# Value projection regrouped into wide paired matmuls in PSUM, with a new add step on the vector engine and reordered attention steps on the tensor, scalar and vector engines

A Trainium2 kernel in raw Bass, reviewed for correctness before it was run.

## The reference

~~~python
import numpy as np
import jax
import jax.numpy as jnp
def _softmax(x, axis=-1):
    return jax.nn.softmax(x, axis=axis)
def _gelu(x):
    return jax.nn.gelu(x, approximate=True)
def _silu(x):
    return jax.nn.silu(x)
def _sigmoid(x):
    return jax.nn.sigmoid(x)
def _layernorm(x, axis=-1, eps=1e-05):
    m = jnp.mean(x, axis=axis, keepdims=True)
    v = jnp.var(x, axis=axis, keepdims=True)
    return (x - m) / jnp.sqrt(v + eps)
def _scatter_add(tgt, idx, src, axis=0):
    return tgt.at[idx].add(src)
def _segment_sum(src, seg, n):
    return jax.ops.segment_sum(src, seg, n)
kernel_name = 'mk_seq_postln_d1_jaxref_r8_5413f3'
def setup_inputs(seed: int=0):
    np.random.seed(seed)
    _w = jnp.asarray
    def _L0_attn_setup():
        import jax, jax.numpy as jnp
        import numpy as np
        DIM = 256
        HEADS = 16
        DIM_HEAD = 128
        INNER = HEADS * DIM_HEAD
        def rotate_half(x):
            x1, x2 = jnp.split(x, 2, axis=-1)
            return jnp.concatenate((-x2, x1), axis=-1)
        def rotary_pos(n, dim_head, dtype):
            inv_freq = 1.0 / 10000.0 ** (jnp.arange(0, dim_head, 2, dtype=jnp.float32) / dim_head)
            seq = jnp.arange(n, dtype=jnp.float32)
            freqs = jnp.einsum('i,j->ij', seq, inv_freq)
            return jnp.concatenate((freqs, freqs), axis=-1).astype(dtype)
        def apply_rotary(pos, t):
            return t * jnp.cos(pos) + rotate_half(t) * jnp.sin(pos)
        key = jax.random.key(seed)
        ks = jax.random.split(key, 9)
        s = 0.02
        return {'x': jax.random.normal(ks[0], (2, 256, DIM), dtype=jnp.float32), 'Wq': jax.random.normal(ks[1], (DIM, INNER), dtype=jnp.float32) * s, 'bq': jnp.zeros((INNER,), dtype=jnp.float32), 'Wk': jax.random.normal(ks[2], (DIM, INNER), dtype=jnp.float32) * s, 'bk': jnp.zeros((INNER,), dtype=jnp.float32), 'Wv': jax.random.normal(ks[3], (DIM, INNER), dtype=jnp.float32) * s, 'bv': jnp.zeros((INNER,), dtype=jnp.float32), 'Wo': jax.random.normal(ks[4], (INNER, DIM), dtype=jnp.float32) * s, 'bo': jnp.zeros((DIM,), dtype=jnp.float32)}
    _L0_attn_in = _L0_attn_setup()
    def _L0_ffn_setup():
        import jax, jax.numpy as jnp
        import numpy as np
        HIDDEN = 256
        INTER = 1024
        B, S = (4, 128)
        def _qmatmul(x, w_int8, scale):
            y = jnp.einsum('bsh,ho->bso', x, w_int8.astype(x.dtype))
            return y * scale
        key = jax.random.key(seed)
        ks = jax.random.split(key, 7)
        x = jax.random.normal(ks[0], (B, S, HIDDEN), dtype=jnp.float32)
        w_gate = jax.random.randint(ks[1], (HIDDEN, INTER), -128, 128, dtype=jnp.int32).astype(jnp.int8)
        w_up = jax.random.randint(ks[2], (HIDDEN, INTER), -128, 128, dtype=jnp.int32).astype(jnp.int8)
        w_down = jax.random.randint(ks[3], (INTER, HIDDEN), -128, 128, dtype=jnp.int32).astype(jnp.int8)
        s_gate = jax.random.uniform(ks[4], (INTER,), dtype=jnp.float32) * 0.02 + 0.001
        s_up = jax.random.uniform(ks[5], (INTER,), dtype=jnp.float32) * 0.02 + 0.001
        s_down = jax.random.uniform(ks[6], (HIDDEN,), dtype=jnp.float32) * 0.02 + 0.001
        return {'x': x, 'w_gate': w_gate, 'w_up': w_up, 'w_down': w_down, 's_gate': s_gate, 's_up': s_up, 's_down': s_down}
    _L0_ffn_in = _L0_ffn_setup()
    _d = {'L0_attn_x': _L0_attn_in['x'], 'L0_attn_Wq': _L0_attn_in['Wq'], 'L0_attn_bq': _L0_attn_in['bq'], 'L0_attn_Wk': _L0_attn_in['Wk'], 'L0_attn_bk': _L0_attn_in['bk'], 'L0_attn_Wv': _L0_attn_in['Wv'], 'L0_attn_bv': _L0_attn_in['bv'], 'L0_attn_Wo': _L0_attn_in['Wo'], 'L0_attn_bo': _L0_attn_in['bo'], 'L0_ffn_w_gate': _L0_ffn_in['w_gate'], 'L0_ffn_w_up': _L0_ffn_in['w_up'], 'L0_ffn_w_down': _L0_ffn_in['w_down'], 'L0_ffn_s_gate': _L0_ffn_in['s_gate'], 'L0_ffn_s_up': _L0_ffn_in['s_up'], 'L0_ffn_s_down': _L0_ffn_in['s_down']}
    _x0 = _d['L0_attn_x']
    _d['L0_attn_x'] = jax.random.normal(jax.random.fold_in(jax.random.key(seed), 1), (4, 1024, 256), dtype=_x0.dtype)
    del _x0
    return _d
def reference(L0_attn_x, L0_attn_Wq, L0_attn_bq, L0_attn_Wk, L0_attn_bk, L0_attn_Wv, L0_attn_bv, L0_attn_Wo, L0_attn_bo, L0_ffn_w_gate, L0_ffn_w_up, L0_ffn_w_down, L0_ffn_s_gate, L0_ffn_s_up, L0_ffn_s_down):
    def _L0_attn_ref(x, Wq, bq, Wk, bk, Wv, bv, Wo, bo):
        import jax, jax.numpy as jnp
        import numpy as np
        DIM = 256
        HEADS = 16
        DIM_HEAD = 128
        INNER = HEADS * DIM_HEAD
        def rotate_half(x):
            x1, x2 = jnp.split(x, 2, axis=-1)
            return jnp.concatenate((-x2, x1), axis=-1)
        def rotary_pos(n, dim_head, dtype):
            inv_freq = 1.0 / 10000.0 ** (jnp.arange(0, dim_head, 2, dtype=jnp.float32) / dim_head)
            seq = jnp.arange(n, dtype=jnp.float32)
            freqs = jnp.einsum('i,j->ij', seq, inv_freq)
            return jnp.concatenate((freqs, freqs), axis=-1).astype(dtype)
        def apply_rotary(pos, t):
            return t * jnp.cos(pos) + rotate_half(t) * jnp.sin(pos)
        b, n, _ = x.shape
        scale = DIM_HEAD ** (-0.5)
        def proj(W, bias):
            t = x @ W + bias
            return t.reshape(b, n, HEADS, DIM_HEAD).transpose(0, 2, 1, 3)
        q = proj(Wq, bq) * scale
        k = proj(Wk, bk)
        v = proj(Wv, bv)
        pos = rotary_pos(n, DIM_HEAD, x.dtype)
        q = apply_rotary(pos, q)
        k = apply_rotary(pos, k)
        sim = jnp.einsum('bhid,bhjd->bhij', q, k)
        causal = jnp.triu(jnp.ones((n, n), dtype=bool), k=1)
        sim = jnp.where(causal, -jnp.finfo(sim.dtype).max, sim)
        attn = jax.nn.softmax(sim, axis=-1)
        out = jnp.einsum('bhij,bhjd->bhid', attn, v)
        out = out.transpose(0, 2, 1, 3).reshape(b, n, INNER)
        return out @ Wo + bo
    def _L0_ffn_ref(x, w_gate, w_up, w_down, s_gate, s_up, s_down):
        import jax, jax.numpy as jnp
        import numpy as np
        HIDDEN = 256
        INTER = 1024
        B, S = (4, 128)
        def _qmatmul(x, w_int8, scale):
            y = jnp.einsum('bsh,ho->bso', x, w_int8.astype(x.dtype))
            return y * scale
        gate = jax.nn.silu(_qmatmul(x, w_gate, s_gate))
        up = _qmatmul(x, w_up, s_up)
        fuse = gate * up
        return _qmatmul(fuse, w_down, s_down)
    x = L0_attn_x
    x = _layernorm(x + _L0_attn_ref(x, L0_attn_Wq, L0_attn_bq, L0_attn_Wk, L0_attn_bk, L0_attn_Wv, L0_attn_bv, L0_attn_Wo, L0_attn_bo), axis=-1)
    x = _layernorm(x + _L0_ffn_ref(x, L0_ffn_w_gate, L0_ffn_w_up, L0_ffn_w_down, L0_ffn_s_gate, L0_ffn_s_up, L0_ffn_s_down), axis=-1)
    return x
_drawn_inputs = setup_inputs
def setup_inputs(seed=0):
    import zlib
    import numpy as np
    out = dict(_drawn_inputs(seed))
    spreads = {'L0_attn_bq': (0.0, 0.8),
     'L0_attn_bk': (0.0, 0.8),
     'L0_attn_bv': (0.0, 0.1),
     'L0_attn_bo': (0.0, 0.1)}
    factors = {'L0_attn_Wq': 8.0, 'L0_attn_Wk': 8.0}
    for name, (base, spread) in spreads.items():
        noise = np.random.default_rng([zlib.crc32(name.encode()), seed]).standard_normal(out[name].shape)
        drawn = base * np.exp(spread * noise) if base else spread * noise
        out[name] = jnp.asarray(drawn.astype(out[name].dtype))
    for name, factor in factors.items():
        out[name] = (out[name] * factor).astype(out[name].dtype)
    return out
~~~

## The kernel before

This version passed the check below.

Parts that the change does not touch are left out, as marked.

~~~python
import numpy as np
import concourse.bass as bass
from concourse import mybir
F32, F32R, BF16, I8 = mybir.dt.float32, mybir.dt.float32r, mybir.dt.bfloat16, mybir.dt.int8
ACT, ALU, AX = mybir.ActivationFunctionType, mybir.AluOpType, mybir.AxisListType
B, N, DIM = 4, 1024, 256
H, D = 16, 128
P = 128
KT = DIM // P
NT = N // P
GQ = 512
TPG = GQ // P
HEADS = B * H
PAIRS = HEADS // 2
INTER = 1024
JT = INTER // P
FG = B * N // GQ
SCALE = D ** -0.5
EPS = 1e-5
MASKED = -1e38
WQKV = 3 * KT * P
def layer(nc, x_rows, x_cols, w_heads, bias_qk, bias_v, wo_heads, bias_o, wg8, wu8, wd8, s_gate, s_up,
          s_down, rope_cos, rope_sin, ident_in, mask_in, out):
    def sb(name, shape, dt=F32):
        return nc.alloc_sbuf_tensor(name, shape, dt)
    def pb(name, cols):
        return nc.alloc_psum_tensor(name, [P, cols], F32)
    def sem(name):
        return nc.alloc_semaphore(name)
    w_split = nc.dram_tensor("w_split", (H, P, 2 * WQKV), F32).ap()
    wo_split = nc.dram_tensor("wo_split", (H // 2, P, 4 * DIM), F32).ap()
    x_split = nc.dram_tensor("x_split", (B, P, 2 * KT * N), F32).ap()
    recip_d = nc.dram_tensor("recip_d", (2, GQ), F32).ap()
    xT = [sb(f"xT{s}", [P, 2, KT, N], F32R) for s in "AB"]
    W = [sb(f"W{s}", [P, 3, 2, KT, P], F32R) for s in "AB"]
    WO = sb("WO", [P, 2, 2, DIM], F32R)
    QK = [sb(f"QK{s}", [P, 2, 2, N], F32R) for s in "AB"]
    V = [sb(f"V{s}", [P, 2, NT, P], F32R) for s in "AB"]
    OT = [sb(f"OT{s}", [P, 2, N], F32R) for s in "AB"]
    prob_at = [[P * sum(TPG * g + z + 1 for z in range(i)) for i in range(TPG + 1)] for g in range(2)]
    prob = [sb(f"prob{g}", [P, prob_at[g][TPG]]) for g in range(2)]
    PT = sb("PT", [P, 2, 2, GQ], F32R)
    resid = sb("resid", [P, B * NT, DIM])
    cos_t = sb("cos_t", [P, N])
    sin_t = sb("sin_t", [P, N])
    proj = sb("proj", [P, 2, GQ])
    swap = sb("swap", [P, 2, GQ])
    rot = sb("rot", [P, 4, GQ])
    norm_o = sb("norm_o", [P, 2, GQ])
    recip_b = sb("recip_b", [P, 2, GQ])
    ident = sb("ident", [P, P])
    ident_b = sb("ident_b", [P, P], BF16)
    mask_b = sb("mask_b", [P, P], BF16)
    bqk = sb("bqk", [P, 2, H])
    bias_m = sb("bias_m", [P, 2, 2])
    bv_t = sb("bv_t", [P, H])
    neg_max = sb("neg_max", [P, NT])
    row_sum = sb("row_sum", [P, NT])
    recip = sb("recip", [P, 2, TPG])
    w8, w32 = (prob[1][:, 0:3 * KT * INTER // 4].bitcast(t).rearrange("p (w n) -> p w n", w=3)
               for t in (I8, mybir.dt.int32))
    sg_t = sb("sg_t", [P, 2, JT])
    bo_b = sb("bo_b", [P, DIM])
    sd_b = sb("sd_b", [P, DIM])
    stats = sb("stats", [P, 6])
    mv = sb("mv", [P, 2, TPG, 2])
    var_eps = sb("var_eps", [P, 2, TPG])
    rstd = sb("rstd", [P, 2, TPG])
    minus_half = sb("minus_half", [P, TPG])
    S = [pb("S0", N), pb("S1", N)]
    TP = [pb("TP0", GQ), pb("TP1", GQ)]
    O = pb("O", GQ)
    PJ = pb("PJ", GQ)
    consts_in, split_out, resid_in = (sem(n) for n in ("consts_in", "split_out", "resid_in"))
    raw_in = [sem("raw_in0"), sem("raw_in1")]
    pro_hi, pro_lo, bv_used, pro_m = (sem(n) for n in ("pro_hi", "pro_lo", "bv_used", "pro_m"))
    W_in = [sem("WA_in"), sem("WB_in")]
    xT_in = [sem("xTA_in"), sem("xTB_in")]
    WO_in = sem("WO_in")
    scored, transposed, attended, chunked, v_made, wo_made = (
        sem(n) for n in ("scored", "transposed", "attended", "chunked", "v_made", "wo_made"))
    exped, pt_hi, chunk_sb, rot_hi, v_hi, o_hi = (
        sem(n) for n in ("exped", "pt_hi", "chunk_sb", "rot_hi", "v_hi", "o_hi"))
    maxed, pt_lo, cos_done, rot_done, v_lo, o_norm, recip_ok, added = (
        sem(n) for n in ("maxed", "pt_lo", "cos_done", "rot_done", "v_lo", "o_norm", "recip_ok", "added"))
    bias_at = sem("bias_at")
    sin_done, rot_lo, o_lo = (sem(n) for n in ("sin_done", "rot_lo", "o_lo"))
    swapped = [sem("swapped0"), sem("swapped1")]
    recip_out = sem("recip_out")
    recip_in = [sem("recip_in0"), sem("recip_in1")]
    def n_scored(n, s):
        return 8 * n + (s + 1)
    def n_step(n, k):
        return 12 * n + (k + 1 - 8)
    def n_four(m, c):
        return 4 * m + (c + 1)
    def n_group(n, g):
        return 2 * n + (g + 1)
    def n_made(n, i):
        return 2 * (n - 2) + (i + 1)
    def n_added(n, i):
        return 2 * (n - 2) + (4 + i + 1)
    def wait(e, s, value):
        if not (isinstance(value, int) and value <= 0):
            e.wait_ge(s, value)
    def timelines(e, run):
        run(-1, 1, False, False, True, False)
        run(0, 0, True, False, True, False)
        run(1, 1, True, True, True, False)
        with e.Fori(1, PAIRS - 1) as it:
            run(it * 2, 0, True, True, True, True)
            run(it * 2 + 1, 1, True, True, True, True)
        run(HEADS - 2, 0, True, True, True, True)
        run(HEADS - 1, 1, True, True, False, True)
        run(HEADS, 0, False, True, False, True)
    def output_of(n, par, s, out_proj):
        if not out_proj:
            return None
        if par == 0:
            slots = {2: 0, 3: 1, 6: 2, 7: 3} if isinstance(n, int) and n == HEADS else {2: 0, 3: 1}
        else:
            slots = {1: 2, 2: 3}
        return (n - par, slots[s]) if s in slots else None
    def output_bank(s):
        return S[(s + 1) % 2][:, GQ:]
    def step(k):
        g, j = (1, k) if k < 8 else (0, k - 8)
        return g, j, max(0, j - TPG * g) * P
    pieces = [("x", (b, t)) for b in range(B) for t in range(KT)] + [("w", h) for h in range(H)] \
        + [("wo", q) for q in range(H // 2)]
    raw_cols = {"x": N, "w": WQKV, "wo": 2 * DIM}
# ... lines 132 to 154 left out
    with nc.Block() as block:
        @block.sync
        def _(sp):
# ... lines 158 to 178 left out
            sp.dma_start(xT[0][:, :, :, :].bitcast(F32).rearrange("p a t n -> p (a t n)"),
                         x_split[0]).then_inc(xT_in[0], 16)
            def run(n, par, own, prev, project, out_proj, next_x=None):
                for s in range(8):
                    if project and s < 4:
                        m, c = n + 1, s
                        wait(sp, chunk_sb, n_four(m, c))
                        for lo, hi in ((0, D // 2), (D // 2, 0)):
                            sp.dma_start(swap[lo:lo + D // 2, c % 2, :],
# ... lines 188 to 192 left out
                    if s == 0 and next_x is not None:
                        b, x = next_x
                        wait(sp, v_made, n_four(n, 3))
                        sp.dma_start(x[:, :, :, :].bitcast(F32).rearrange("p a t n -> p (a t n)"),
                                     x_split[bass.ds(b, 1), :, :].rearrange("b p n -> (b p) n")
                                     ).then_inc(xT_in[1 if par == 0 else 0], 16)
            def reciprocals(n, g, out_part):
                if out_part:
                    wait(sp, recip_ok, n_group(n, g))
                    sp.dma_start(recip_d[g].rearrange("(p t) -> p t", p=P), recip[:, g, :]
                                 ).then_inc(recip_out, 16)
# ... lines 204 to 234 left out
        def _(pool):
            def run(n, par, own, prev, project, out_proj):
                m = n + 1
                for s in range(8):
# ... lines 239 to 250 left out
                    if project and 3 <= s < 7:
                        c = s - 3
                        wait(pool, rot_hi, n_four(m, c))
                        half = slice((c // 2) * GQ, (c // 2 + 1) * GQ)
                        q = QK[1 - par]
# ... lines 256 to 277 left out
            with pool.Fori(1, FG - 1) as g:
                gates(g, True)
            gates(FG - 1, False)
        @block.scalar
        def _(act):
            copy = lambda o, i: nc.scalar.activation(o, i, ACT.Copy)
            for i in range(len(pieces) + 1):
                if i < len(pieces):
# ... lines 286 to 291 left out
                if i >= 1:
                    wait(act, raw_in[(i - 1) % 2], 16 * ((i - 1) // 2 + 1))
                    wait(act, split_out, 16 * (i - 2))
                    hi, lo, raw = split_views(i - 1)
                    copy(hi, raw).then_inc(pro_hi, 1)
            act.wait_ge(bv_used, H // 2)
            act.wait_ge(split_out, 16 * len(pieces))
            act.dma_start(W[0][:, :, :, :, :].bitcast(F32).rearrange("p q a t c -> p (q a t c)"),
                          w_split[0]).then_inc(W_in[0], 16)
            wait(act, pro_m, 2)
            def run(n, par, own, prev, project, out_proj):
                m, nxt = n + 1, 1 - par
                if project:
                    at = slice(m % H, m % H + 1) if isinstance(m, int) else bass.ds(m & (H - 1), 1)
                    nc.scalar.copy(bias_m[:, nxt, :], bqk[:, :, at].rearrange("p b h -> p (b h)")
                                   ).then_inc(bias_at, 1)
                    wait(act, bias_at, m + 1)
                for s in range(8):
                    if s < 4:
                        if own:
                            softmax(n, s)
                        if project:
                            chunk_out(m, nxt, s)
                        if prev:
                            probs_hi(n, 2 * s)
                    elif project:
                        v = s - 4
                        wait(act, v_made, n_four(m, v))
                        wait(act, attended, n_step(n, 7))
                        copy(V[nxt][:, 0, 2 * v:2 * v + 2, :].rearrange("p t d -> p (t d)"),
                             PJ[:, 0:2 * P]).then_inc(v_hi, 1)
                    if own and s >= 4:
                        softmax(n, s)
                    if prev and s in (0, 4):
                        g = s // 4
                        o = slice(g * GQ, (g + 1) * GQ)
                        wait(act, o_norm, n_group(n - 1, g))
                        if not isinstance(n, int) or n > 2:
                            wait(act, added, n_added(n, -1) if par == 0 else n_added(n - 1, 2 * g + 1))
                        copy(OT[nxt][:, 0, o], norm_o[:, g, :]).then_inc(o_hi, 1)
                    if project and 3 <= s < 7:
                        c = s - 3
                        half = slice((c // 2) * GQ, (c // 2 + 1) * GQ)
                        wait(act, rot_done, n_four(m, c))
                        copy(QK[nxt][:, c % 2, 0, half], rot[:, c, :]).then_inc(rot_hi, 1)
                    if s < 4 and prev:
                        probs_hi(n, 2 * s + 1)
                    if s >= 4 and own:
                        probs_hi(n, s + 4)
                    if s == 0 and n_has(n, project):
                        wait(act, v_made, n_four(n, 3))
                        wait(act, chunk_sb, n_four(n, 3))
                        act.dma_start(W[par][:, :, :, :, :].bitcast(F32).rearrange("p q a t c -> p (q a t c)"),
                                      w_split[bass.ds((n + 2) & (H - 1), 1), :, :].rearrange("b p n -> (b p) n")
                                      if not isinstance(n, int) else w_split[(n + 2) % H]
                                      ).then_inc(W_in[par], 16)
                    if s == 3 and par == 1 and own:
                        wait(act, wo_made, 2 * (n - 1))
                        pair = (n - 1) >> 1
                        act.dma_start(WO[:, :, :, :].bitcast(F32).rearrange("p h a c -> p (h a c)"),
                                      wo_split[bass.ds(pair & (H // 2 - 1), 1), :, :].rearrange("b p n -> (b p) n")
                                      if not isinstance(n, int) else wo_split[pair % (H // 2)]
                                      ).then_inc(WO_in, 16)
            def n_has(n, project):
                return project and not (isinstance(n, int) and n + 2 >= HEADS)
            def probs_hi(n, k):
                g, j, c0 = step(k)
                wait(act, transposed, n_step(n, k))
                wait(act, attended, n_step(n, k) - 2)
                copy(PT[:, k % 2, 0, c0:], TP[k % 2][:, c0:]).then_inc(pt_hi, 1)
            def softmax(n, s):
                g, i, cols = s // TPG, s % TPG, (s + 1) * P
                wait(act, maxed, n_scored(n, s))
                wait(act, transposed, n_step(n, 7) if g else n_step(n - 1, 11))
                wait(act, recip_ok, n_group(n - 1, g))
                nc.scalar.activation(prob[g][:, prob_at[g][i]:prob_at[g][i] + cols], S[s % 2][:, 0:cols], ACT.Exp,
                                     bias=neg_max[:, s:s + 1], scale=1.0,
                                     accum_out=row_sum[:, s:s + 1]).then_inc(exped, 1)
            def chunk_out(m, m_par, c):
                wait(act, chunked, n_four(m, c))
                wait(act, rot_done, n_four(m, c) - 2)
                nc.scalar.activation(proj[:, c % 2, :], S[c % 2][:, GQ:], ACT.Identity,
                                     bias=bias_m[:, m_par, c % 2:c % 2 + 1],
                                     scale=SCALE if c % 2 == 0 else 1.0).then_inc(chunk_sb, 1)
            timelines(act, run)
            for i, dst in enumerate(ffn_w):
                if i < 2:
                    act.wait_ge(wo_made, 4 * PAIRS)
                    act.wait_ge(w8_in, 48)
                    copy(dst, w8[:, i, :]).then_inc(w_ready, 1)
            def fixed_x1(g, t):
                at = g * TPG + t
# ... lines 384 to 386 left out
                wait(act, xt_up, 2 * g)
                copy(x1[:, t, :], row).then_inc(x1_in, 1)
            for t in range(TPG):
                fixed_x1(0, t)
            act.wait_ge(xt_up, 1)
            copy(x1T[:, 0, 0, :], TP[0][:, :]).then_inc(xt_hi, 1)
            act.wait_ge(xt_up, 2)
            copy(x1T[:, 0, 1, :], TP[1][:, :]).then_inc(xt_hi, 1)
            def gates(g, more):
                for j in range(JT):
# ... lines 397 to 401 left out
                    wait(act, downed, 4 * g)
                    copy(fuse[j % 2][:, 0, j // 2, :], fuse_f[:, j % 2, :]).then_inc(fuse_hi, 1)
                    if more and j > TPG:
                        fixed_x1(g + 1, j - TPG - 1)
                if more:
                    fixed_x1(g + 1, 3)
                    for t in range(KT):
                        act.wait_ge(xt_up, 2 * g + (t + 3))
                        copy(x1T[:, 0, t, :], TP[t][:, :]).then_inc(xt_hi, 1)
            gates(0, True)
            with act.Fori(1, FG - 1) as g:
                gates(g, True)
            gates(FG - 1, False)
        @block.vector
        def _(dve):
            sub = lambda o, a, b: nc.vector.tensor_tensor(o, a, b, ALU.subtract)
            dve.wait_ge(consts_in, 16 * 10)
            nc.vector.tensor_copy(ident_b[:, :], ident[:, :]).then_inc(pro_m, 1)
            nc.vector.tensor_scalar(bqk[:, 0, :], bqk[:, 0, :], SCALE, None, ALU.mult).then_inc(pro_m, 1)
            nc.vector.tensor_copy(mask_b[:, :], rot[:, 0, 0:P]).then_inc(pro_m, 1)
            for i, (kind, idx) in enumerate(pieces):
                hi, lo, raw = split_views(i)
                dve.wait_ge(pro_hi, i + 1)
                sub(lo, raw, hi.bitcast(F32)).then_inc(pro_lo, 1)
            dve.wait_ge(bv_used, H // 2)
            nc.vector.tensor_tensor(bo_b[:, :], bo_b[:, :], PJ[:, 0:DIM], ALU.add).then_inc(pro_m, 1)
            dve.wait_ge(resid_in, 16 * B)
            nc.vector.memset(stats[:, :], 0.0).then_inc(added, 4)
            dve.wait_ge(pro_m, 4)
            def run(n, par, own, prev, project, out_proj):
                m, nxt = n + 1, 1 - par
                for s in range(8):
                    if own:
                        wait(dve, scored, n_scored(n, s))
                        nc.vector.tensor_reduce(neg_max[:, s:s + 1], S[s % 2][:, 0:(s + 1) * P], AX.X, ALU.max,
                                                negate=True).then_inc(maxed, 1)
                    if prev and s in (0, 4):
                        g = s // 4
                        wait(dve, attended, n_step(n - 1, 11) if g == 0 else n_step(n, 7))
                        wait(dve, recip_in[g], 16 * n)
                        wait(dve, o_lo, n_group(n - 1, g) - 2)
                        by_tile = lambda x: x.rearrange("d (t p) -> d t p", p=P)
                        nc.vector.tensor_tensor(by_tile(norm_o[:, g, :]), by_tile(O[:, :]),
                                                recip_b[:, g, :].rearrange("d (p t) -> d t p", p=P),
                                                ALU.mult).then_inc(o_norm, 1)
                    if s >= 4 and project:
                        v = s - 4
                        wait(dve, v_hi, n_four(m, v))
                        vs = lambda a: V[nxt][:, a, 2 * v:2 * v + 2, :].rearrange("p t d -> p (t d)")
                        sub(vs(1), PJ[:, 0:2 * P], vs(0).bitcast(F32)).then_inc(v_lo, 1)
                    if project and 2 <= s < 6:
                        c = s - 2
                        wait(dve, sin_done, n_four(m, c))
                        wait(dve, cos_done, n_four(m, c))
                        nc.vector.tensor_tensor(rot[:, c, :], rot[:, c, :], swap[:, c % 2, :],
                                                ALU.add).then_inc(rot_done, 1)
                    done = output_of(n, par, s, out_proj)
                    if done:
                        add_output(s, *done)
                    if s < 4 and prev:
                        probs_lo(n, 2 * s)
                    if s < 4 and project:
                        rotate_cos(s, m)
                    if s < 4 and prev:
                        probs_lo(n, 2 * s + 1)
                    if s >= 4 and own:
                        probs_lo(n, s + 4)
                    if own and s == 4:
                        reciprocal(n, 0)
                    if prev and s == 0:
                        reciprocal(n - 1, 1)
            def probs_lo(n, k):
                g, j, c0 = step(k)
                wait(dve, pt_hi, n_step(n, k))
                sub(PT[:, k % 2, 1, c0:], TP[k % 2][:, c0:],
                    PT[:, k % 2, 0, c0:].bitcast(F32)).then_inc(pt_lo, 1)
            def add_output(s, n, i):
                wait(dve, wo_made, n_made(n, i))
                wait(dve, added, n_added(n, -1))
                if isinstance(n, int):
                    at = ((n - 2) // H) * NT + 2 * i
                    rows = resid[:, at:at + 2, :]
                else:
                    rows = resid[:, bass.ds((((n - 2) >> 4) & (B - 1)) * NT + 2 * i, 2), :]
                rows = rows.rearrange("p a c -> p (a c)")
                nc.vector.tensor_tensor(rows, rows, output_bank(s), ALU.add).then_inc(added, 1)
            def rotate_cos(c, m):
                half = slice((c // 2) * GQ, (c // 2 + 1) * GQ)
                wait(dve, chunk_sb, n_four(m, c))
                wait(dve, rot_lo, n_four(m - 1, c))
                nc.vector.tensor_tensor(rot[:, c, :], proj[:, c % 2, :], cos_t[:, half],
                                        ALU.mult).then_inc(cos_done, 1)
            def reciprocal(n, g):
                wait(dve, exped, n_scored(n, 4 * g + 3))
                wait(dve, recip_out, 16 * (n_group(n, g) - 2))
                nc.vector.reciprocal(recip[:, g, :], row_sum[:, 4 * g:4 * g + 4]).then_inc(recip_ok, 1)
            timelines(dve, run)
            dve.wait_ge(added, n_added(HEADS, 3))
            dve.wait_ge(w8_in, 48)
            nc.vector.tensor_copy(ffn_w[2], w8[:, 2, :]).then_inc(w_ready, 1)
            def row_of(at):
                return resid[:, at, :] if isinstance(at, int) else \
                    resid[:, bass.ds(at, 1), :].rearrange("p a c -> p (a c)")
            def moments(which, t, row, chain):
                dve.wait_ge(ln, chain)
                dve.nop(nofuse=True)
                nc.vector.bn_stats(stats[:, :], row).then_inc(ln, 1)
                dve.wait_ge(ln, chain + 1)
                dve.nop(nofuse=True)
                nc.vector.bn_aggr(mv[:, which, t, :], stats[:, :]).then_inc(ln, 1)
            def add_eps(which, chain):
                dve.wait_ge(ln, chain)
                nc.vector.tensor_scalar(var_eps[:, which, :], mv[:, which, :, 1], EPS, None,
                                        ALU.add).then_inc(ln, 1)
            def normalise(which, t, row, done):
                nc.vector.tensor_scalar(row, row, mv[:, which, t, 0:1], rstd[:, which, t:t + 1], ALU.subtract,
                                        ALU.mult).then_inc(done, 1)
            def first_sums(g, t, chain):
                row = row_of(g * TPG + t)
                wait(dve, x1_done, TPG * g)
                wait(dve, ln, chain)
                nc.vector.tensor_tensor(row, row, bo_b[:, :], ALU.add).then_inc(ln, 1)
                moments(0, t, row, chain + 1)
            for t in range(TPG):
# ... lines 526 to 530 left out
            for t in range(KT):
                dve.wait_ge(xt_hi, t + 1)
                sub(x1T[:, 1, t, :], TP[t][:, :], x1T[:, 0, t, :].bitcast(F32)).then_inc(xt_lo, 1)
            def gates(g, more):
                chain = g * (LN1 + LN2) + LN1
# ... lines 536 to 549 left out
                if more:
                    for t in range(KT):
                        dve.wait_ge(xt_hi, 2 * g + (t + 3))
                        sub(x1T[:, 1, t, :], TP[t][:, :], x1T[:, 0, t, :].bitcast(F32)).then_inc(xt_lo, 1)
                chain = chain + (LN1 if more else 0)
                wait(dve, y_done, TPG * g)
                for t in range(TPG):
# ... lines 557 to 561 left out
                    dve.wait_ge(ln, at + 1)
                    nc.vector.tensor_tensor(row, row, down_s[:, :], ALU.add).then_inc(ln, 1)
                    moments(1, t, row, at + 2)
                add_eps(1, chain + 4 * TPG)
# ... lines 566 to 573 left out
        def _(pe):
# ... lines 575 to 577 left out
            for q, i in enumerate(wo_at):
                wait(pe, raw_in[i % 2], 16 * (i // 2 + 1))
                for h in range(2):
                    hd = 2 * q + h
                    last = mm(PJ[:, 0:DIM], bv_t[:, hd:hd + 1].to_broadcast([P, P]),
                              raw_buf(i)[:, h * DIM:(h + 1) * DIM], start=hd == 0, stop=hd == H - 1)
                last.then_inc(bv_used, 1)
            pe.wait_ge(pro_m, 3)
            def run(n, par, own, prev, project, out_proj):
                m, nxt = n + 1, 1 - par
                def scores(s):
                    q, k = QK[par][:, 0], QK[par][:, 1]
                    wait(pe, rot_lo, n_four(n, 1 if s < 4 else 3))
                    wait(pe, exped, n_scored(n, s) - 2)
                    if s >= 4:
                        wait(pe, chunk_sb, n_four(m, s % 2 + 2) if project else 0)
                    output_read(s)
                    cols = (s + 1) * P
                    banks = [(a, min(a + GQ, cols)) for a in range(0, cols, GQ)]
                    for part_q, part_k in ((0, 0), (0, 1), (1, 0)):
                        for a, b in banks:
                            mm(S[s % 2][:, a:b], QK[par][:, 0, part_q, s * P:(s + 1) * P],
                               QK[par][:, 1, part_k, a:b], start=(part_q, part_k) == (0, 0),
                               stop=part_q == 1 and b != cols)
                    mm(S[s % 2][:, cols - P:cols], ident_b[:, :], mask_b[:, :], start=False, stop=True
                       ).then_inc(scored, 1)
                def transposes(k):
                    g, j, c0 = step(k)
                    wait(pe, exped, n_scored(n, 3) if g == 0 else n_scored(n - 1, 7))
                    wait(pe, pt_lo, n_step(n, k) - 2)
                    for i in range(c0 // P, TPG):
                        last = nc.tensor.transpose(TP[k % 2][:, i * P:(i + 1) * P],
                                                   prob[g][:, prob_at[g][i] + j * P:prob_at[g][i] + (j + 1) * P],
                                                   ident[:, :])
                    last.then_inc(transposed, 1)
                def attend(nn, k, who):
                    g, j, c0 = step(k)
                    if j == 0:
                        head = nn - 1 if g else nn
                        wait(pe, v_lo, n_four(head, 3))
                        wait(pe, o_norm, n_group(head, g) - 1)
                    wait(pe, pt_lo, n_step(nn, k))
                    v = V[who]
                    last_j = TPG * (g + 1) - 1
                    mm(O[:, c0:], v[:, 0, j, :], PT[:, k % 2, 0, c0:], start=j == 0, stop=False)
                    mm(O[:, c0:], v[:, 1, j, :], PT[:, k % 2, 0, c0:], start=False, stop=False)
                    mm(O[:, c0:], v[:, 0, j, :], PT[:, k % 2, 1, c0:], start=False, stop=j == last_j
                       ).then_inc(attended, 1)
                def chunk(c):
                    half = slice((c // 2) * GQ, (c // 2 + 1) * GQ)
                    if c == 0:
                        x_and_w()
                    wait(pe, exped, n_scored(n, c) - 2 if own else n_scored(n - 1, 7))
                    if c >= 2:
                        wait(pe, chunk_sb, n_four(m, c) - 2)
                    output_read(c)
                    for i, (pw, px) in enumerate(((0, 0), (0, 1), (1, 0))):
                        for t in range(KT):
                            last = mm(S[c % 2][:, GQ:], W[nxt][:, c % 2, pw, t, :], xT[par][:, px, t, half],
                                      start=i == 0 and t == 0, stop=i == 2 and t == KT - 1)
                    last.then_inc(chunked, 1)
                def x_and_w():
                    it = (n + par) >> 1 if not isinstance(n, int) else (n + par) // 2
                    wait(pe, W_in[nxt], 8 * (m - nxt) + 16)
                    seq = it // 8 if isinstance(n, int) else (n + par) >> 4
                    wait(pe, xT_in[par], seq * 16 + 16)
                def v_pair(v):
                    wait(pe, v_lo, n_four(m, v) - 1)
                    for t2 in range(2):
                        tok = slice((2 * v + t2) * P, (2 * v + t2 + 1) * P)
                        for i, (px, pw) in enumerate(((0, 0), (0, 1), (1, 0))):
                            for t in range(KT):
                                last = mm(PJ[:, t2 * P:(t2 + 1) * P], xT[par][:, px, t, tok],
                                          W[nxt][:, 2, pw, t, :], start=i == 0 and t == 0,
                                          stop=i == 2 and t == KT - 1)
                    last.then_inc(v_made, 1)
                def output_read(s):
                    before = output_of(n, par, s - 1, out_proj)
                    if before:
                        wait(pe, added, n_added(*before))
                def output(s, nn, i):
                    if i == 0:
                        wait(pe, WO_in, 8 * (nn - 2) + 16)
                    wait(pe, o_lo, n_group(nn - 1, i // 2))
                    if project:
                        wait(pe, chunk_sb, n_four(m, s - 1))
                    wait(pe, added, n_added(nn, i - 1))
                    for tile in range(2):
                        tok = slice((2 * i + tile) * P, (2 * i + tile + 1) * P)
                        order = [(h, a, b) for h in range(2) for a, b in ((0, 0), (0, 1), (1, 0))]
                        for z, (h, po, pw) in enumerate(order):
                            last = mm(output_bank(s)[:, tile * DIM:(tile + 1) * DIM], OT[h][:, po, tok],
                                      WO[:, h, pw, :], start=z == 0, stop=z == len(order) - 1)
                    last.then_inc(wo_made, 1)
                for s in range(8):
                    if own:
                        scores(s)
                    if s < 4 and project:
                        chunk(s)
                    if s >= 4 and project:
                        v_pair(s - 4)
                    made = output_of(n, par, s, out_proj)
                    if made:
                        output(s, *made)
                    if prev and s == 0:
                        attend(n - 1, 11, nxt)
                        transposes(0)
                        transposes(1)
                    elif prev and s < 4:
                        attend(n, 2 * s - 2, nxt)
                        transposes(2 * s)
                        attend(n, 2 * s - 1, nxt)
                        transposes(2 * s + 1)
                    elif prev and s == 4:
                        attend(n, 6, nxt)
                        attend(n, 7, nxt)
                    if own and s >= 4:
                        if s > 4:
                            attend(n, s + 3, par)
                        transposes(s + 4)
            wait(pe, pro_m, 4)
            timelines(pe, run)
            def x1_transposes(g):
                pe.wait_ge(x1_in, g * TPG + TPG)
                wait(pe, xt_lo, 2 * g)
                for t in range(KT):
                    for i in range(TPG):
                        last = nc.tensor.transpose(TP[t][:, i * P:(i + 1) * P], x1[:, i, t * P:(t + 1) * P],
                                                   ident[:, :])
                    last.then_inc(xt_up, 1)
            pe.wait_ge(added, n_added(HEADS, 3))
            x1_transposes(0)
            pe.wait_ge(w_ready, 3)
            def group(g, more):
                pe.wait_ge(xt_lo, 2 * g + 2)
                for j in range(JT):
                    wait(pe, silued, 8 * g + (j - 1))
                    wait(pe, fused, 8 * g + (j - 1))
                    for u in range(2):
                        for t in range(KT):
                            for part in range(2):
                                last = mm(S[j % 2][:, u * GQ:(u + 1) * GQ],
                                          ffn_w[u].rearrange("p (t c) -> p t c", t=KT)[:, t, j * P:(j + 1) * P],
                                          x1T[:, part, t, :], start=t == 0 and part == 0,
                                          stop=t == KT - 1 and part == 1)
                        last.then_inc(gate_up, 1)
                for i in range(TPG):
                    if more and i == 2:
                        x1_transposes(g + 1)
                    dst = (O, PJ)[i % 2]
                    wait(pe, ln, g * (LN1 + LN2) + ((2 if more else 1) * LN1 + 4 * (i - 2) + 1) if i >= 2
                         else g * (LN1 + LN2) + LN1)
                    for j in range(JT):
                        if i == 0:
                            pe.wait_ge(fuse_lo, 8 * g + (j + 1))
                        for part in range(2):
                            last = mm(dst[:, 0:DIM], fuse[j % 2][:, part, j // 2, i * P:(i + 1) * P],
                                      ffn_w[2].rearrange("p (j c) -> p j c", j=JT)[:, j, :],
                                      start=j == 0 and part == 0, stop=j == JT - 1 and part == 1)
                    last.then_inc(downed, 1)
            group(0, True)
            with pe.Fori(1, FG - 1) as g:
                group(g, True)
            group(FG - 1, False)
def rope_tables():
    inv = (1.0 / 10000.0 ** (np.arange(0, D, 2, dtype=np.float32) / np.float32(D))).astype(np.float32)
# ... lines 744 to 747 left out
def kernel(**inputs):
# ... lines 749 to 779 left out
    for name, v in arrays.items():
        v = np.ascontiguousarray(v)
        feed[f"in_{name}"] = v
        args[name] = nc.dram_tensor(f"in_{name}", v.shape, mybir.dt.from_np(v.dtype), kind="ExternalInput").ap()
    args["out"] = nc.dram_tensor("out", (B * N, DIM), F32, kind="ExternalOutput").ap()
# ... lines 785 to 788 left out
~~~

## The change

The value projection multiplies the high part of x by the high and low parts of Wv in one 256-column matmul, so each token tile needs four matmuls instead of six. The two partial results sit side by side in the PJ bank, and the vector engine combines them while it splits V into high and low parts, through a small scratch tile `v_rest` and a semaphore `v_sub`. The second-half steps are also reordered: probability transposes and their evacuation go ahead of the value work, and the value matmuls fill the wait before the next attend.

~~~diff
--- before.py
+++ after.py
@@ -45,8 +45,9 @@
     sin_t = sb("sin_t", [P, N])
     proj = sb("proj", [P, 2, GQ])
     swap = sb("swap", [P, 2, GQ])
     rot = sb("rot", [P, 4, GQ])
+    v_rest = sb("v_rest", [P, 2, P])
     norm_o = sb("norm_o", [P, 2, GQ])
     recip_b = sb("recip_b", [P, 2, GQ])
     ident = sb("ident", [P, P])
     ident_b = sb("ident_b", [P, P], BF16)
@@ -70,8 +71,9 @@
     S = [pb("S0", N), pb("S1", N)]
     TP = [pb("TP0", GQ), pb("TP1", GQ)]
     O = pb("O", GQ)
     PJ = pb("PJ", GQ)
+    v_psum = PJ[:, :].rearrange("p (t a d) -> p t a d", t=2, a=2)
     consts_in, split_out, resid_in = (sem(n) for n in ("consts_in", "split_out", "resid_in"))
     raw_in = [sem("raw_in0"), sem("raw_in1")]
     pro_hi, pro_lo, bv_used, pro_m = (sem(n) for n in ("pro_hi", "pro_lo", "bv_used", "pro_m"))
     W_in = [sem("WA_in"), sem("WB_in")]
@@ -80,10 +82,10 @@
     scored, transposed, attended, chunked, v_made, wo_made = (
         sem(n) for n in ("scored", "transposed", "attended", "chunked", "v_made", "wo_made"))
     exped, pt_hi, chunk_sb, rot_hi, v_hi, o_hi = (
         sem(n) for n in ("exped", "pt_hi", "chunk_sb", "rot_hi", "v_hi", "o_hi"))
-    maxed, pt_lo, cos_done, rot_done, v_lo, o_norm, recip_ok, added = (
-        sem(n) for n in ("maxed", "pt_lo", "cos_done", "rot_done", "v_lo", "o_norm", "recip_ok", "added"))
+    maxed, pt_lo, cos_done, rot_done, v_sub, v_lo, o_norm, recip_ok, added = (
+        sem(n) for n in ("maxed", "pt_lo", "cos_done", "rot_done", "v_sub", "v_lo", "o_norm", "recip_ok", "added"))
     bias_at = sem("bias_at")
     sin_done, rot_lo, o_lo = (sem(n) for n in ("sin_done", "rot_lo", "o_lo"))
     swapped = [sem("swapped0"), sem("swapped1")]
     recip_out = sem("recip_out")
@@ -313,14 +315,17 @@
                         if project:
                             chunk_out(m, nxt, s)
                         if prev:
                             probs_hi(n, 2 * s)
-                    elif project:
+                            probs_hi(n, 2 * s + 1)
+                    if s >= 4 and own:
+                        probs_hi(n, s + 4)
+                    if s >= 4 and project:
                         v = s - 4
                         wait(act, v_made, n_four(m, v))
                         wait(act, attended, n_step(n, 7))
-                        copy(V[nxt][:, 0, 2 * v:2 * v + 2, :].rearrange("p t d -> p (t d)"),
-                             PJ[:, 0:2 * P]).then_inc(v_hi, 1)
+                        copy(V[nxt][:, 0, 2 * v:2 * v + 2, :],
+                             v_psum[:, :, 0, :]).then_inc(v_hi, 1)
                     if own and s >= 4:
                         softmax(n, s)
                     if prev and s in (0, 4):
                         g = s // 4
@@ -333,12 +338,8 @@
                         c = s - 3
                         half = slice((c // 2) * GQ, (c // 2 + 1) * GQ)
                         wait(act, rot_done, n_four(m, c))
                         copy(QK[nxt][:, c % 2, 0, half], rot[:, c, :]).then_inc(rot_hi, 1)
-                    if s < 4 and prev:
-                        probs_hi(n, 2 * s + 1)
-                    if s >= 4 and own:
-                        probs_hi(n, s + 4)
                     if s == 0 and n_has(n, project):
                         wait(act, v_made, n_four(n, 3))
                         wait(act, chunk_sb, n_four(n, 3))
                         act.dma_start(W[par][:, :, :, :, :].bitcast(F32).rearrange("p q a t c -> p (q a t c)"),
@@ -434,8 +435,10 @@
                     if own:
                         wait(dve, scored, n_scored(n, s))
                         nc.vector.tensor_reduce(neg_max[:, s:s + 1], S[s % 2][:, 0:(s + 1) * P], AX.X, ALU.max,
                                                 negate=True).then_inc(maxed, 1)
+                    if s >= 4 and own:
+                        probs_lo(n, s + 4)
                     if prev and s in (0, 4):
                         g = s // 4
                         wait(dve, attended, n_step(n - 1, 11) if g == 0 else n_step(n, 7))
                         wait(dve, recip_in[g], 16 * n)
@@ -446,10 +449,15 @@
                                                 ALU.mult).then_inc(o_norm, 1)
                     if s >= 4 and project:
                         v = s - 4
                         wait(dve, v_hi, n_four(m, v))
-                        vs = lambda a: V[nxt][:, a, 2 * v:2 * v + 2, :].rearrange("p t d -> p (t d)")
-                        sub(vs(1), PJ[:, 0:2 * P], vs(0).bitcast(F32)).then_inc(v_lo, 1)
+                        wait(dve, v_lo, n_four(m, v) - 1)
+                        tiles = slice(2 * v, 2 * v + 2)
+                        sub(v_rest[:, :, :], v_psum[:, :, 0, :], V[nxt][:, 0, tiles, :].bitcast(F32)
+                            ).then_inc(v_sub, 1)
+                        wait(dve, v_sub, n_four(m, v))
+                        nc.vector.tensor_tensor(V[nxt][:, 1, tiles, :], v_rest[:, :, :], v_psum[:, :, 1, :],
+                                                ALU.add).then_inc(v_lo, 1)
                     if project and 2 <= s < 6:
                         c = s - 2
                         wait(dve, sin_done, n_four(m, c))
                         wait(dve, cos_done, n_four(m, c))
@@ -463,10 +471,8 @@
                     if s < 4 and project:
                         rotate_cos(s, m)
                     if s < 4 and prev:
                         probs_lo(n, 2 * s + 1)
-                    if s >= 4 and own:
-                        probs_lo(n, s + 4)
                     if own and s == 4:
                         reciprocal(n, 0)
                     if prev and s == 0:
                         reciprocal(n - 1, 1)
@@ -644,13 +650,14 @@
                 def v_pair(v):
                     wait(pe, v_lo, n_four(m, v) - 1)
                     for t2 in range(2):
                         tok = slice((2 * v + t2) * P, (2 * v + t2 + 1) * P)
-                        for i, (px, pw) in enumerate(((0, 0), (0, 1), (1, 0))):
-                            for t in range(KT):
-                                last = mm(PJ[:, t2 * P:(t2 + 1) * P], xT[par][:, px, t, tok],
-                                          W[nxt][:, 2, pw, t, :], start=i == 0 and t == 0,
-                                          stop=i == 2 and t == KT - 1)
+                        w = W[nxt][:, 2]
+                        mm(v_psum[:, t2, :, :], xT[par][:, 0, 0, tok], w[:, :, 0, :], start=True, stop=False)
+                        for t in range(KT):
+                            mm(v_psum[:, t2, 0, :], xT[par][:, 1, t, tok], w[:, 0, t, :], start=False, stop=False)
+                        last = mm(v_psum[:, t2, :, :], xT[par][:, 0, 1, tok], w[:, :, 1, :],
+                                  start=False, stop=True)
                     last.then_inc(v_made, 1)
                 def output_read(s):
                     before = output_of(n, par, s - 1, out_proj)
                     if before:
@@ -673,10 +680,8 @@
                     if own:
                         scores(s)
                     if s < 4 and project:
                         chunk(s)
-                    if s >= 4 and project:
-                        v_pair(s - 4)
                     made = output_of(n, par, s, out_proj)
                     if made:
                         output(s, *made)
                     if prev and s == 0:
@@ -687,15 +692,18 @@
                         attend(n, 2 * s - 2, nxt)
                         transposes(2 * s)
                         attend(n, 2 * s - 1, nxt)
                         transposes(2 * s + 1)
-                    elif prev and s == 4:
+                    if s == 4 and prev:
                         attend(n, 6, nxt)
+                    if s >= 4 and own:
+                        transposes(s + 4)
+                    if s >= 4 and project:
+                        v_pair(s - 4)
+                    if s == 4 and prev:
                         attend(n, 7, nxt)
-                    if own and s >= 4:
-                        if s > 4:
-                            attend(n, s + 3, par)
-                        transposes(s + 4)
+                    if s > 4 and own:
+                        attend(n, s + 3, par)
             wait(pe, pro_m, 4)
             timelines(pe, run)
             def x1_transposes(g):
                 pe.wait_ge(x1_in, g * TPG + TPG)
~~~

## The check

The check is the build for the chip, then a run in the instruction-level simulator with its race detector on. The run must end, and the outputs must be finite and agree with the reference within bounds. The ways it can end:

A. it passes
B. a data race: two accesses to the same memory (SBUF, PSUM or DRAM) that nothing orders, a PSUM bank conflict among them
C. a semaphore race: a wait that different increments can meet, or an increment or clear that is not ordered with a wait and can change what the wait sees
D. deadlock or hang: instructions wait on each other for ever, whether the build finds the cycle, the simulator stops, or the run times out
E. NaN or inf turns up in an output or on the way
F. wrong values: finite, but they differ from the reference by more than the check allows
G. a read of memory that was never written or still holds another tile's data, or an access out of bounds
H. the build refuses the kernel: no space, an operand or instruction that the hardware rules do not allow, or a check of the builder such as low-precision accumulation
I. the chip stops the program with an error

## The review, before the run

**PJ layout and arithmetic.** `v_psum` views 512 fp32 columns, exactly one bank, as t=2, a=2, d=128.
- For each tile, a=0 receives hi·Whi for both t plus both lo·Whi terms. a=1 receives hi·Wlo for both t. These are the old six products.
- The opening `start=True` matmul covers all 256 columns, so every later accumulation lands on set bits.
- The t2=1 start clears the whole bank's bits, but the t2=0 group is already finished and its data stays. The old code did the same.
- Operand shapes agree: out [P,2,128], stationary [P,128], moving `w[:, :, 0, :]` [P,2,128].
- V high is the rounded a0. V low is (a0 − high) + a1. This is sound numerically.
- Each vector instruction has only one PSUM input.

**PJ ordering.** PE waits for `v_lo` n_four(m,v)−1 and ACT waits for `v_made`. The subtract waits for `v_hi`, and the add follows on DVE. `v_lo` now fires on the add, so PE cannot overwrite a1 early. ACT and DVE never read the bank together.

**`v_rest`.** The read after write is closed by `wait(dve, v_sub, n_four(m, v))`. Reuse is closed by `wait(dve, v_lo, n_four(m, v) - 1)`. Both counters rise four per projected head, starting at m=0. The first wait is for 0 and is skipped.

**V[nxt] reuse.** `v_pair(0)` precedes `attend(n, 7)`, but it writes only PJ. ACT still has `wait(act, attended, n_step(n, 7))` before writing V. The low half follows through `v_hi`.

**Step counters.** `transposed`, `pt_hi`, `pt_lo` and `attended` still rise in the order 0..11. Step 8 is 12n+1.
- `transposes(8)` needs `pt_lo` 12n−1, which is step 6, finished at s=3.
- `probs_hi(8)` needs `attended` 12n−1, and `attend(n, 6)` precedes it on PE.
- `probs_hi(9)` needs step 7, issued at s=4.
- `probs_hi(10)` needs step 8, issued at s=5.

PT and TP therefore stay protected.

**Deadlock at s=4.**
- PE runs scores, attend 6, transposes 8, v_pair 0, attend 7. None of these waits on second-half work of ACT or DVE beyond s=3.
- ACT runs probs_hi 8, v_hi, softmax 4.
- DVE runs reduce, probs_lo 8, o_norm after attend 7, then V.
- At s=5 PE needs `v_lo` of pair 0 and then `o_norm`; DVE supplies both at s=4.
- `scores(6)` needs softmax 4, which ACT reaches.

No cycle appears.

**First half.** `probs_hi(2s+1)` now precedes the O and rotary copies. It needs transposes 2s+1 and attend 2s−1, which depend on the previous s of DVE. At s=0, attend (n−1, 11) and both transposes need only `pt_lo` and `exped` from the previous head. DVE's `o_norm` does not wait on ACT's copy of the same s.

**Edges.**
- n=−1 and n=0 have nonpositive targets in `wait(act, attended, n_step(n, 7))`, so those waits are skipped.
- n=HEADS−1 omits the V work on all three engines.
- n=HEADS runs attend 6 and 7 under the new plain `if`.

**O bank, prob, S banks.** attend 8 still waits for the group-1 `o_norm`. softmax into prob[1] still waits for transposes 7. The S-bank waits are untouched. W and xT reloads wait for `v_made`, which is still on the last value matmul.

**SBUF.** The visible allocations come to about 210,456 bytes per partition, and `v_rest` adds 1,024, giving about 211,480. The Trainium skill's SBUF page gives about 208 KiB usable, or 212,992. It fits, provided the omitted lines hold only views.

**Least trust.** Two places deserve it: the SBUF margin of roughly 1.5 KB, and the 256-column float32r matmul with a two-dimensional moving operand and a narrower accumulation inside its group. `attend` already narrows inside a group, so the latter has a precedent.

Chances: A 88, B 3, C 1, D 3, E 0.5, F 1.5, G 0.5, H 2, I 0.5.

Forecast: A

## The result

The version passed the check.

## Which parts matter

Each of these was run through the same check:

- the change without its part at lines 321 to 340 (from `copy(V[nxt][:, 0, 2 * v:2 * v + 2, :].rearrange("p t d -> p (t d)"),`) of the kernel before: failed with a data race ("PsumBankConflict: PSUM bank conflict (core 0): Activation READ(TP0) and the earlier DVE READ(TP0) both use PSUM bank 4, partitions 0-31, and nothing orders them: the earlier instruction is DVE instruction #65 and engine Activation is only synchronized with DVE instructions through #64. Two engines may not access one 2048-byte PSUM bank within the same 32-partition quadrant at the same time, reads included and whether or not their bytes overlap (here partitions 0-127 on DVE and 0-127 on Activation): the bank is one single-ported RAM per partition and the ")
- the change without its part at lines 438 to 451 (from `if prev and s in (0, 4):`) of the kernel before: deadlocked ("DeadlockException: Deadlock detected! / simulate(): machine quiescent with 27 timeline(s) still parked — deadlock: /   core 0 I-1107: parked on SemWait { wait: SyncWait { sync_type: semaphore, id: 115, ant_name: Some("transposed"), wait_mode: sem_ge_imm, wait_value: Some(3), wait_reg: None }, receive_overhead_ns: 4 }")
- the change without its part at lines 467 to 652 (from `if s >= 4 and own:`) of the kernel before: read memory that it had not written, or went out of bounds ("RuntimeError: Attempt to read data for psum tensor PJ (id: 6) accessed memory that's partially uninitialized")

## Why

The version passes. Three runs, each with a part of the change left out, show which pairings hold it together.

**One layout for PJ on every engine.** `v_psum` puts tile t2, half a at columns 256·t2 + 128·a, so the second tile's main sum sits in columns 256 to 383.
- The run without lines 467 to 652 restored the old `mm(PJ[:, t2 * P:(t2 + 1) * P], ...)`, which writes only columns 0 to 255. The prologue's bias sum also writes only `PJ[:, 0:DIM]`.
- The new ACT copy of `v_psum[:, :, 0, :]` would then read columns nobody wrote. The run stopped on "psum tensor PJ (id: 6) accessed memory that's partially uninitialized". The message names no engine, but that copy is PJ's first reader after `v_pair` in the first trip.

**Each step evacuated once on ACT.** The run without lines 321 to 340 kept the new early `probs_hi` calls and the old late ones.
- Counting DVE compute instructions from one: 37 in the prologue, 16 in run(-1), and 10 in run(0) up to s=3. That makes #64 the s=4 reduce and #65 `probs_lo(0, 8)`.
- ACT's softmax for s=4 orders it behind the reduce through `maxed`. The second `probs_hi(0, 8)` then reads TP0 with nothing ordering it against #65, as the tool said. S0 and S1 fill banks 0 to 3, so TP0 is bank 4.
- In the full change ACT's next read of that TP bank follows a later transposition, which waits on `wait(pe, pt_lo, n_step(n, k) - 2)`.

**Each step also evacuated by DVE.** The run without lines 438 to 451 lost the early `probs_lo(n, s + 4)` while the late one stayed removed, so steps 8 to 11 had no `pt_lo`.
- In PE order, attend 8 of head 0 (s=5) stands before `transposes(10)` (s=6). Attend 8 waits for `pt_lo` 1, which nobody raises.
- ACT's `probs_hi(0, 10)` waits for `transposed` 12·0+10+1−8 = 3, the value in the message. ACT waits for PE, and PE waits for a DVE step that no longer exists.

**Accumulation in one bank.** `mm(v_psum[:, t2, :, :], ..., start=True, stop=False)` opens both halves, and only then do the narrower matmuls add to half 0. Opening with a 128-column matmul was not run; a start clears the bits of the whole bank, half 1's included. The second tile's start does not disturb the first tile's data, because that group is finished. The PSUM page of the Trainium skill says such a start clears bits and leaves the data.

**When PJ is free.** `v_lo` is raised by the add, the last reader of PJ, and PE waits for `n_four(m, v) - 1`. Raising it on the subtract would have let PE overwrite half 1 under the add and let attend read V too early (not run).

**The scratch tile.** `wait(dve, v_sub, n_four(m, v))` orders the add behind the subtract, and `wait(dve, v_lo, n_four(m, v) - 1)` orders the next subtract behind the add. Dropping either was not run.

**V reuse after the reorder.** `v_pair(0)` precedes `attend(n, 7)` on PE but writes only PJ. ACT still holds `wait(act, attended, n_step(n, 7))` before it writes V.

**What is not settled.** Each left-out part mixed several edits and stopped at its first failure. No run isolates the `v_sub` waits, the half-1 sum or PE's new order. The pass shows only that they are right together, and no error size or speed is shown.

## On a chip

The pass leaves open how float32r products round on the chip when the moving operand is a two-level pattern, and whether the reorder saves time; nothing shown settles either. The `v_sub` wait should be kept on the chip, because the VectorE page of the Trainium skill reports that back-to-back vector instructions without a semaphore can read stale data.

## The review in hindsight

The forecast was right. The deciding steps were the PJ paragraphs and the step counters: "`v_lo` now fires on the add, so PE cannot overwrite a1 early", and the check that `transposed`, `pt_hi`, `pt_lo` and `attended` "still rise in the order 0..11" with real values such as 12n−1. The s=4 walk through PE, ACT and DVE then closed the deadlock question. The SBUF sum of about 211,480 bytes agrees with a build that accepted the kernel.

One gap is mild. The review put the least trust in the SBUF margin and the wide matmul, while two of the three runs turn on something it only implied: that every moved `probs_hi` and `probs_lo` call was both inserted once and deleted once. Listing calls per step and engine before and after the change would have stated it outright. The third run turns on all engines sharing the new PJ columns, and there the review worked out the writer's layout and the DVE arithmetic correctly.

## What to carry to other kernels

When a change moves a counted step within an engine's stream, check that each engine still runs it exactly once: in these runs a doubled evacuation became a PSUM bank conflict and a missing one a deadlock. When a PSUM layout changes, list every writer and reader of the bank with column numbers, since an old writer under a new reader left columns unwritten. Raise the semaphore that frees a bank on its last reader, and check that every other reader is ordered before that one.
